# A change to a kernel

A Trainium2 kernel in raw Bass. Each change is traced through the code before it is run; then its result is given, and at the end why.

## The inputs

From the reference program:

~~~python
kernel_name = 'mk_xattn_ffn_d2_seqx_r4_6bf1f6'
~~~

The reference program's inputs, by name, type and shape:

~~~text
x: float32 [16, 128, 512]
ctx_2048: float32 [16, 128, 512]
L0_xattn_Wi: float32 [1536, 16]
L0_xattn_bi: float32 [16]
L0_xattn_Wf: float32 [1536, 16]
L0_xattn_bf: float32 [16]
L0_xattn_ln_scale: float32 [512]
L0_ffn_rms_weight: float32 [512]
L0_ffn_router_w: float32 [512, 8]
L0_ffn_w_gate: float32 [8, 512, 256]
L0_ffn_w_up: float32 [8, 512, 256]
L0_ffn_w_down: float32 [8, 256, 512]
L0_ffn_sw_gate: float32 [512, 256]
L0_ffn_sw_up: float32 [512, 256]
L0_ffn_sw_down: float32 [256, 512]
L1_xattn_q_w: float32 [512, 2048]
L1_xattn_q_b: float32 [2048]
L1_xattn_k_w: float32 [512, 2048]
L1_xattn_k_b: float32 [2048]
L1_xattn_v_w: float32 [512, 2048]
L1_xattn_v_b: float32 [2048]
L1_xattn_ki_w: float32 [512, 2048]
L1_xattn_ki_b: float32 [2048]
L1_xattn_vi_w: float32 [512, 2048]
L1_xattn_vi_b: float32 [2048]
L1_xattn_o_w: float32 [2048, 512]
L1_xattn_o_b: float32 [512]
L1_xattn_nq_s: float32 [2048]
L1_xattn_nkt_s: float32 [2048]
L1_xattn_nki_s: float32 [2048]
L1_ffn_weight: float32 [512, 512]
L1_ffn_bias: float32 [512]
~~~

## The kernel

This version passes the check below. Parts that the changes do not touch are left out, as marked.

~~~python
from contextlib import ExitStack
import numpy as np
import concourse.bass as bass
from concourse import mybir
F32 = mybir.dt.float32
F32R = mybir.dt.float32r
BF16 = mybir.dt.bfloat16
U32 = mybir.dt.uint32
ALU = mybir.AluOpType
ACT = mybir.ActivationFunctionType
AX = mybir.AxisListType.X
P = 128
B, S, D = 16, 128, 512
T = B * S
C = D // P
GB = 4
G = B // GB
N = GB * S
H0, DH0 = 16, 32
E, F = 8, 256
FC = F // P
TILES = 2 * T // P + E - 1
H1, DH1 = 16, 128
INNER = H1 * DH1
FAR = 1e30
FIRST = 1
DEFERRED = [(2, G - 1), (3, G - 1)]
PARKED = 146144
TAIL = (1, G - 1)
TAIL_W, TAIL_V = 119328, 193568
WO, Q_AHEAD = 129760, 195296
PROB = Q_AHEAD + 4 * N * 4
X_LEAD, X_TRAIL = 115232, 59712
KEY_RAW, KEY_SPLIT = 160288, 195104
TAIL_BANKS = [0, 1, 3, 7]
TAIL_IN_HEADS = 3
LAST_LATE = []
LATE_BANKS = [2, 3, 0, 1]
class Own:
    def __init__(self, eng, sem):
        self.eng, self.sem, self.base, self.done, self.i, self.per = eng, sem, 0, 0, 0, 0
    def enter(self, i, per):
        self.base, self.done, self.i, self.per = self.base + self.done, 0, i, per
    def leave(self, trips):
        assert self.done == self.per, (self.done, self.per)
        self.base, self.done, self.i, self.per = self.base + trips * self.per, 0, 0, 0
    def __call__(self, ins):
        ins.then_inc(self.sem, 1)
        self.done += 1
        self.eng.wait_ge(self.sem, self.i * self.per + (self.base + self.done))
class Phase:
    over = []
    def __init__(self, nc, name):
        self.nc, self.name, self.stack, self.sems = nc, name, ExitStack(), []
    def __enter__(self):
        self.stack.__enter__()
        return self
    def __exit__(self, *a):
        self.stack.__exit__(*a)
        Phase.over.append(self.sems)
    @classmethod
    def clear_over(cls, nc):
        for sems in cls.over:
            if sems:
                nc.clear_and_free_semaphores(sems)
        cls.over = []
    def sb(self, name, shape, dt=F32):
        return self.stack.enter_context(self.nc.sbuf_tensor(f"{self.name}_{name}", shape, dt))
    def sem(self, name):
# ... lines 70 to 77 left out
def three_passes(nc, out, lead_l, trail_l, lead_r, trail_r, first, last):
    nc.tensor.matmul(out, lead_l, lead_r, start=first, stop=False)
    nc.tensor.matmul(out, lead_l, trail_r, start=False, stop=False)
    return nc.tensor.matmul(out, trail_l, lead_r, start=False, stop=last)
# ... lines 82 to 120 left out
def values_and_gates(nc, K, M, A, E1, x_split, lead, trail, keep, a, v_dram, tail_dram, split_dram, xn_dram, ct_dram, g_dram):
    with Phase(nc, "values") as ph:
# ... lines 123 to 125 left out
        OF = [(q, g * GB + b) for q, g in FOURS for b in range(GB)]
        UNITS = len(OF)
        OPENS = [OF.index((q, 0)) for q in range(QUADS)] + [UNITS]
# ... lines 129 to 131 left out
        GATES = [20 + (UNITS - 13 - 20) // 3 * g for g in range(G)]
# ... lines 133 to 141 left out
        wl, wt = E1.split[:, :, 0], E1.split[:, :, 1]
# ... lines 143 to 176 left out
        ps = K.ps
# ... lines 178 to 180 left out
        def _(sp):
# ... lines 182 to 204 left out
            def load_g(k):
                sp.dma_start(A.gmax[:, k, :], g_dram[k * 2 * N:(k + 1) * 2 * N].partition_broadcast(P)
                             ).then_inc(A.g_ring[k], 16)
# ... lines 208 to 213 left out
            for u in range(UNITS):
# ... lines 215 to 250 left out
                for g in range(G):
                    if u == GATES[g] + 4:
# ... lines 253 to 255 left out
                        if g == G - 1:
                            for c in range(C):
                                sp.dma_start(A.kT[:, c, :], ct_dram[c, :, 0:N]).then_inc(A.kT_ring[c], 16)
                    if u == GATES[g] + 9:
# ... lines 260 to 262 left out
                        if g == 2:
                            sp.wait_ge(wt_done, QUADS * C)
                            sp.wait_ge(g_stored, 16)
                            load_g(2)
                            load_g(3)
                        if g == G - 1:
                            sp.wait_ge(xT_stored, 16 * G)
                            sp.wait_ge(x_product, G * C)
                            for c in range(2):
                                sp.dma_start(A.q[:, c, :], xn_dram[c, :, 0:N]).then_inc(A.q_ring[c], 16)
                            load_g(0)
                            load_g(1)
# ... lines 275 to 305 left out
        def _(act):
# ... lines 307 to 337 left out
            for u in range(GB, UNITS):
# ... lines 339 to 393 left out
        def _(dve):
# ... lines 395 to 454 left out
            for u in range(GB, UNITS):
# ... lines 456 to 493 left out
        def _(pe):
# ... lines 495 to 576 left out
            for u in range(GB, UNITS):
# ... lines 578 to 590 left out
def tail_unit(nc, ps, split, tail_w, b):
    rows = slice(b * S, (b + 1) * S)
    for c in range(C):
        ins = three_passes(nc, ps[:, TAIL_BANKS[b], :], split[:, 1, 0, c, rows], split[:, 1, 1, c, rows], tail_w[:, 0, c],
                           tail_w[:, 1, c], c == 0, c == C - 1)
    return ins
def heads_and_keys(nc, K, M, A, E1, tail_dram, tail_w, tail_v, ctx_dram, ln_scale, xn_dram, ct_dram, g_dram, split_dram, b_dram, k_dram, rk):
    PER = H0
    PAIRS = PER // 2
# ... lines 600 to 604 left out
    AHEAD = 5
    UNITS = PER * G
# ... lines 607 to 612 left out
    KEY_BANKS = (6, 7, 1)
# ... lines 614 to 620 left out
    with Phase(nc, "heads") as ph:
        sb, sem = ph.sb, ph.sem
        ctx, kT, q, gmax = A.ctx, A.kT, A.q, A.gmax
        loaded_ctx, g_ring, q_ring, kT_ring = A.loaded_ctx, A.g_ring, A.q_ring, A.kT_ring
# ... lines 625 to 643 left out
        split, raw, wl, wt = E1.split, A.raw, A.wl, A.wt
        loaded_w = sem("loaded_w")
        own_dve, own_pool, ctx1_done = sem("own_dve"), sem("own_pool"), sem("ctx1_done")
        qk, masked, dec_done, c_done, pv, h_done = (
            sem("qk"), sem("masked"), sem("dec_done"), sem("c_done"), sem("pv"), sem("h_done"))
# ... lines 649 to 654 left out
        product, key_done, ksq_done, total_done = sem("product"), sem("key_done"), sem("ksq_done"), sem("total_done")
        sums, rk_done = sem("sums"), sem("rk_done")
        csum_done, cmean_done, ht_done, quad_turned = sem("csum_done"), sem("cmean_done"), sem("ht_done"), sem("quad_turned")
        tail_loaded, tail_product, tail_kept = sem("tail_loaded"), sem("tail_product"), sem("tail_kept")
        held_act, held_pool, held_sp = sem("held_act"), sem("held_pool"), sem("held_sp")
        def after(g, n):
            if n < PER:
                return g, n
            return ((g + 1) % G if isinstance(g, int) else within(nc, (g + 1) & (G - 1), G - 1)), n - PER
# ... lines 664 to 667 left out
        def lagging(g, n, step):
            q, m = divmod(n, PER)
            if not isinstance(g, int) or 0 <= (g + q) * PER + m < UNITS:
                step(g + q, m)
        def keys_at(g, n, off, step, first):
            if first and n + off < PER:
# ... lines 674 to 682 left out
        early_agg, early_root, early_ms, early_rms = sem("early_agg"), sem("early_root"), sem("early_ms"), sem("early_rms")
        late_agg, late_root = sem("late_agg"), sem("late_root")
        cut_lead, cut_trail = sem("cut_lead"), sem("cut_trail")
        EARLY = (G - 1) * GB
        block = ph.block()
        ps = K.ps
        @block.sync
        def _(sp):
            def load_ctx(g, b):
                sp.dma_start(ctx[:, b, :], ctx_dram[bass.ds(g * GB + b, 1)].rearrange("b s d -> s (b d)")
                             ).then_inc(loaded_ctx, 16)
            def load_q(g, c):
                sp.dma_start(q[:, c % 2, :], xn_dram[c, :, bass.ds(g * N, N)]).then_inc(q_ring[c % 2], 16)
            def load_kT(g, c):
                sp.dma_start(kT[:, c, :], ct_dram[c, :, bass.ds(g * N, N)]).then_inc(kT_ring[c], 16)
            def load_g(g, k):
                sp.dma_start(gmax[:, k % 4, :], g_dram[bass.ds((g * PAIRS + k) * 2 * N, 2 * N)]
                             .partition_broadcast(P)).then_inc(g_ring[k % 4], 16)
            sp.dma_start(kbias[:], b_dram.rearrange("(h p) -> p h", p=P), allow_slow_non_contiguous=True
                         ).then_inc(kbias_loaded, 16)
            sp.dma_start(lnb[:], ln_scale.partition_broadcast(P)).then_inc(loaded_w, 16)
            def next_raw(g, m):
                u = unit_number(g, m)
                v = FORMED[u] if u in FORMED else u if u < 2 else 0
                if v % 2 and v // 2 + 2 < VISITS // 2:
                    sp.wait_ge(wt_done, v + 1)
                    A.load_raw(sp, (v // 2 + 2) % (PER // 2))
            def body(g, first, last=False):
                for n in range(PER):
                    if not first and not last and n == PER - 2 - LAG:
# ... lines 713 to 734 stand in the diff
                        load_ctx(1, n - 1)
                    if g + 2 < G and n == PER - GB:
                        sp.wait_ge(ctx1_done, g + 2)
                    if g + 2 < G and n >= PER - GB:
                        load_ctx(g + 2, n - PER + GB)
                    if first and LAG <= n < LAG + 2 * C:
                        A.load_split(sp, 1, n - LAG)
                    if n == LAG and last:
                        sp.wait_ge(A.v_stored, 16 * ((H1 // 4 * G - len(DEFERRED)) // 2))
                        for w, at in zip(E1.weights, (0, C * F, 2 * C * F)):
                            rows = w.shape[0] // P
                            sp.dma_start(E1.raw[:, at:at + rows * w.shape[-1]].rearrange("p (c f) -> p c f", c=rows),
                                         w.rearrange("(c p) f -> p c f", p=P)).then_inc(E1.loaded, 16)
                        sp.dma_start(E1.wcol[:], E1.rms.rearrange("(c p) -> p c", p=P), allow_slow_non_contiguous=True
                                     ).then_inc(E1.small_loaded, 16)
                        sp.dma_start(E1.rw[:], E1.router.rearrange("(c p) e -> p c e", p=P)).then_inc(E1.small_loaded, 16)
                    keys_at(g, n, 1, next_raw, first)
            sp.wait_ge(qk, 4)
            load_q(0, 2)
            body(0, True)
            for g in range(1, G - 1):
                body(g, False)
            body(G - 1, False, True)
# ... lines 758 to 772 stand in the diff
            sp.wait_ge(E1.small_loaded, 32)
            for k in range(2):
                sp.wait_ge(raw_loaded[k], 16 * (VISITS // 4))
        def piece(t, b):
            return t[:, b * H0:(b + 1) * H0]
        @block.gpsimd
        def _(pool):
            pool.sem_inc(norm_done, FIRST)
            pool.sem_inc(res_done, FIRST)
            own = Own(pool, own_pool)
            own(nc.gpsimd.memset(ctx1[:, :, :, :, LAST_E:], 1.0))
            def mask(g, n):
                h = n % PER
                pool.wait_ge(g_ring[h // 2 % 4], (g * (PAIRS // 4) + n // 8 + 1) * 16)
                ph.hold(pool, held_pool)
                t = gmax[:, h // 2 % 4, h % 2 * N:(h % 2 + 1) * N].rearrange("p (b s) -> p b s", b=GB)
                nc.gpsimd.affine_select(out=t, in_=t, compare_op=ALU.is_ge, fill=FAR, base=0,
                                        pattern=[[0, GB], [1, S]], channel_multiplier=-1).then_inc(masked, 1)
            def value(g, count, b):
                if b == 0:
                    pool.wait_ge(cmean_done, count + 1)
                    if g > 1:
                        pool.wait_ge(pv, (count - 1) * QUADS)
                ins = nc.gpsimd.tensor_tensor(ctx1[:, half(g), b, :, 0:LAST_E],
                                              ctx[:, b, :].rearrange("p (h e) -> p h e", e=DH0)[:, :, 0:LAST_E],
                                              piece(cmean, b).unsqueeze(2).broadcast_to([P, H0, LAST_E]), ALU.subtract)
                if b == GB - 1:
                    ins.then_inc(ctx1_done, 1)
            def scale(g, b):
                if b == 0:
                    pool.wait_ge(fac_done, g + 1)
                    ph.hold(pool, held_pool)
                ins = nc.gpsimd.tensor_tensor(piece(sq, b), piece(raw_heads(g), b),
                                              piece(small[:, 5], b).unsqueeze(2).broadcast_to([P, H0, DH0]), ALU.mult)
                if b == GB - 1:
                    ins.then_inc(norm_done, 1)
            def weigh(g, b):
                if b == 0:
                    pool.wait_ge(norm_done, FIRST + g + 1)
                    ph.hold(pool, held_pool)
                out = piece(sq, b).rearrange("p h e -> p (h e)")
                ins = nc.gpsimd.tensor_tensor(out, out, lnb[:], ALU.mult)
                if b == GB - 1:
                    ins.then_inc(scale_done, 1)
            def add(g, b):
                if b == 0:
                    pool.wait_ge(scale_done, g + 1)
                    ph.hold(pool, held_pool)
                xg = K.x[:, bass.ds(g * GB + b, 1), :].rearrange("p a d -> p (a d)")
                ins = nc.gpsimd.tensor_tensor(xg, xg, piece(sq, b).rearrange("p h e -> p (h e)"), ALU.add)
                if b == GB - 1:
# ... lines 824 to 830 stand in the diff
                            value(g + 1, g + 1, b)
                    if not first:
                        for at, step in ((8, scale), (10, weigh), (12, add)):
                            if at <= n < at + 2:
                                step(g - 1, 2 * (n - at))
                                step(g - 1, 2 * (n - at) + 1)
            for n in range(2):
                mask(0, n)
            for b in range(GB):
                value(0, 0, b)
            for n in range(2, AHEAD):
                mask(0, n)
            pool.wait_ge(loaded_w, 16)
            body(0, True)
            for g in range(1, G):
                body(g, False)
            pool.wait_ge(E1.loaded, 48)
            pool.wait_ge(product, CLOSES[G - 2] + 1)
            parts = [slice(k * 512, (k + 1) * 512) for k in range(2 * C * F // 512)]
            for k, cols in enumerate(parts):
                nc.gpsimd.tensor_scalar(E1.gate_up[0][:, cols], E1.raw[:, cols], 1.0, None, ALU.mult).then_inc(cut_lead, 1)
                if k:
                    prev = parts[k - 1]
                    pool.wait_ge(cut_lead, k)
                    nc.gpsimd.tensor_tensor(E1.gate_up[1][:, prev], E1.raw[:, prev], E1.gate_up[0][:, prev].bitcast(F32),
                                            ALU.subtract).then_inc(cut_trail, 1)
            pool.wait_ge(cut_lead, len(parts))
            nc.gpsimd.tensor_tensor(E1.gate_up[1][:, parts[-1]], E1.raw[:, parts[-1]],
                                    E1.gate_up[0][:, parts[-1]].bitcast(F32), ALU.subtract).then_inc(cut_trail, 1)
            pool.wait_ge(cut_trail, len(parts))
            Phase.clear_over(nc)
        @block.scalar
        def _(act):
            nc.scalar.activation(K.scrap[:], K.ones[:, 0:1], ACT.Exp)
            def exp(g, n, first):
                act.wait_ge(masked, g * PER + n + 1)
                if not (first and n < 2):
                    act.wait_ge(c_done, g * PER + n - 1)
                ph.hold(act, held_act)
                g1, h = after(g, n)
                for b in range(GB):
                    ins = nc.scalar.activation(dec[:, n % 2, b], gmax[:, h // 2 % 4, h % 2 * N + b * S:h % 2 * N + (b + 1) * S],
                                               ACT.Exp, scale=-1.0,
                                               bias=M.nat[:, 0, bass.ds(g1, 1), b, h:h + 1].rearrange("p a h -> p (a h)"))
                ins.then_inc(dec_done, 1)
# ... lines 876 to 883 left out
                rows = slice(part * 2 * H0, (part + 1) * 2 * H0)
                nc.scalar.activation(sq[:, rows], raw_heads(g)[:, rows, :], ACT.Square).then_inc(sq_done, 1)
            def deviation(g):
                act.wait_ge(var_done, g + 1)
                nc.scalar.activation(small[:, 4], small[:, 3], ACT.Sqrt, bias=K.eps6[:, 0:1]).then_inc(std_done, 1)
            def weight_lead(g, m):
                u = unit_number(g, m)
                if u in FORMED:
                    v = FORMED[u]
                    act.wait_ge(product, LAST_OF[v - 2] + 1)
                    A.weight_lead(act, KEYS[FIRST_OF[v]][0], v // 4)
            def keep_key(g, m):
                u = unit_number(g, m)
                if isinstance(g, int) and u == 0:
                    act.wait_ge(kbias_loaded, 16)
                act.wait_ge(product, u + 1)
                if from_unit(g, m, 2):
                    act.wait_ge(key_stored[m % 2], (g * (PER // 2) + m // 2) * 16)
                ph.hold(act, held_act)
                h, of, _ = KEYS[u]
                nc.scalar.activation(key[:, m % 2, :], ps[:, KEY_BANKS[u % 3], :], ACT.Identity, bias=kbias[:, h:h + 1]
                                     ).then_inc(key_done, 1)
                if from_unit(g, m, 2):
                    act.wait_ge(total_done, u - 1)
                ph.hold(act, held_act)
                nc.scalar.activation(ksq[:, m % 2, :], ps[:, KEY_BANKS[u % 3], :], ACT.Square, bias=kbias[:, h:h + 1]
                                     ).then_inc(ksq_done, 1)
                act.wait_ge(key_done, u + 1)
                ph.hold(act, held_act)
                act.dma_start(k_dram[h, :, of * N:(of + 1) * N], key[:, m % 2, :]).then_inc(key_stored[m % 2], 16)
# ... lines 914 to 920 stand in the diff
                            row_sums(g - 1)
                        if n == 4 or n == 5:
                            square(g - 1, n - 4)
                        if n == 7:
                            deviation(g - 1)
            exp(0, 0, True)
            exp(0, 1, True)
            body(0, True)
            for g in range(1, G):
                body(g, False)
            last = G - 1
            for m in range(PER - LAG, PER + 1):
                if m < PER - LAG + 2:
                    weight_lead(last, m + 1)
                keep_key(last, m - 1)
                if m == PER - LAG:
                    row_sums(last)
                if m == PER - LAG + 1:
                    weight_lead(last, m + 2)
                    square(last, 0)
                    square(last, 1)
                    act.wait_ge(early_agg, 1)
                    nc.scalar.activation(K.rstd[:, 0:EARLY], K.mv[:, 0:EARLY, 1], ACT.Sqrt, bias=K.eps5[:, 0:1]
                                         ).then_inc(early_root, 1)
                if m == PER - LAG + 3:
                    deviation(last)
                if m == PER:
                    act.wait_ge(early_ms, 1)
                    nc.scalar.activation(msq[:], msq[:], ACT.Sqrt, bias=K.eps6[:, 0:1]).then_inc(early_rms, 1)
            def keep_tail(b):
                act.wait_ge(tail_product, b + 1)
                if b == 0:
# ... lines 953 to 966 stand in the diff
                act.wait_ge(key_stored[k], 16 * (UNITS // 2))
        @block.vector
        def _(dve):
            own = Own(dve, own_dve)
            def decayed(g, n, first):
                dve.wait_ge(qk, g * PER + n // 4 * 4 + 4)
                dve.wait_ge(dec_done, g * PER + n + 1)
                if not (first and n < RING):
                    dve.wait_ge(pv, g * QUADS + n // 4)
                nc.vector.scalar_tensor_tensor(cmat[:, n % RING].rearrange("p b s -> p (b s)"), ps[:, 2 + n % 4, :],
                                               DH0 ** -0.5, dec[:, n % 2].rearrange("p b s -> p (b s)"),
                                               ALU.mult, ALU.mult).then_inc(c_done, 1)
            def divisor(g):
                dve.wait_ge(abs_done, g + 1)
                own(nc.vector.tensor_tensor(small[:, 1], small[:, 0],
                                            M.nat[:, 1, bass.ds(g, 1)].rearrange("p a b h -> p (a b h)"), ALU.max))
                own(nc.vector.tensor_scalar(small[:, 1], small[:, 1], 1e-6, None, ALU.add))
                own(nc.vector.reciprocal(small[:, 1], small[:, 1]))
            def context_sum(g, b):
                if b == 0:
                    dve.wait_ge(loaded_ctx, (g + 1) * GB * 16)
                    if g:
                        dve.wait_ge(ctx1_done, g)
                nc.vector.tensor_reduce(piece(cmean, b), ctx[:, b, :].rearrange("p (h e) -> p h e", e=DH0), AX, ALU.add
                                        ).then_inc(csum_done, 1)
                if b == GB - 1:
                    dve.wait_ge(csum_done, (g + 1) * GB)
                    nc.vector.tensor_scalar(cmean[:], cmean[:], 1.0 / DH0, None, ALU.mult).then_inc(cmean_done, 1)
            def gather(g, c):
                dve.wait_ge(pv, g * QUADS + c + 1)
# ... lines 997 to 1008 left out
                if part:
                    own(ins)
                    nc.vector.tensor_scalar(raw_heads(g)[:, :, LAST_E], small[:, 2], -1.0, None, ALU.mult).then_inc(centred, 1)
            def variance(g, part):
                dve.wait_ge(sq_done, 2 * g + part + 1)
                rows = slice(part * 2 * H0, (part + 1) * 2 * H0)
                ins = nc.vector.tensor_reduce(small[:, 3, rows], sq[:, rows], AX, ALU.add)
                if part:
                    own(ins)
                    own(nc.vector.scalar_tensor_tensor(small[:, 3], small[:, 3], 1.0 / DH0, small[:, 1], ALU.mult, ALU.mult))
                    nc.vector.tensor_tensor(small[:, 3], small[:, 3], small[:, 1], ALU.mult).then_inc(var_done, 1)
            def factor(g):
                dve.wait_ge(std_done, g + 1)
                own(nc.vector.reciprocal(small[:, 4], small[:, 4]))
                nc.vector.tensor_tensor(small[:, 5], small[:, 4], small[:, 1], ALU.mult).then_inc(fac_done, 1)
            def weight_trail(g, m):
                u = unit_number(g, m)
                if u in FORMED:
                    v = FORMED[u]
                    A.weight_trail(dve, v, KEYS[FIRST_OF[v]][0])
            def add_square(g, m):
                dve.wait_ge(ksq_done, unit_number(g, m) + 1)
                u = unit_number(g, m)
                of = KEYS[u][1]
                t = total[:, of * N:(of + 1) * N]
                if u == OPENS[of]:
                    nc.vector.tensor_copy(t, ksq[:, m % 2, :]).then_inc(total_done, 1)
                else:
                    dve.wait_ge(total_done, unit_number(g, m))
                    nc.vector.tensor_tensor(t, t, ksq[:, m % 2, :], ALU.add).then_inc(total_done, 1)
            def body(g, first):
# ... lines 1040 to 1046 stand in the diff
                        elif not first:
                            quad(g - 1, QUADS - 1)
                    at = n - (7 if first else 3)
                    if g + 1 < G and at in (0, 1):
                        context_sum(g + 1, 2 * at)
                        context_sum(g + 1, 2 * at + 1)
                    keys_at(g, n, 1, weight_trail, first)
                    keys_at(g, n, -1, add_square, first)
                    if not first:
                        if n == 1:
                            divisor(g - 1)
                        if n == 1 or n == 2:
                            close(g - 1, n - 1)
                        if n == 5 or n == 6:
                            variance(g - 1, n - 5)
                        if n == 7:
                            factor(g - 1)
                        if n >= PER - GB // 2:
                            if n == PER - GB // 2:
                                dve.wait_ge(res_done, FIRST + g)
                            for b in range(2):
                                row_stats.batch((g - 1) * GB + 2 * (n - PER + GB // 2) + b)
            for b in range(GB):
                context_sum(0, b)
            decayed(0, 0, True)
            body(0, True)
            for g in range(1, G):
                body(g, False)
            last = G - 1
            def finish(m):
                if m + 1 < PER:
                    weight_trail(last, m + 1)
                add_square(last, m - 1)
            finish(PER - LAG)
            quad(last, QUADS - 1)
            divisor(last)
            finish(PER - LAG + 1)
            close(last, 0)
            close(last, 1)
            weight_trail(last, PER - LAG + 3)
# ... lines 1087 to 1090 left out
            variance(last, 0)
            add_square(last, PER - LAG + 1)
            variance(last, 1)
# ... lines 1094 to 1099 left out
            factor(last)
            dve.wait_ge(fac_done, G)
            for b in range(GB):
                r = slice(b * H0, (b + 1) * H0)
                ins = nc.vector.tensor_tensor(sq[:, r, :], raw_heads(last)[:, r, :],
# ... lines 1105 to 1109 left out
            xg = K.x[:, last * GB:, :]
            own(nc.vector.tensor_tensor(xg, xg, out, ALU.add))
            for b in range(last * GB, B):
# ... lines 1113 to 1117 left out
            for b in range(last * GB, B):
# ... lines 1119 to 1123 left out
        def _(pe):
            def scores(g, n, first):
                c = n // 4
                pe.wait_ge(kT_ring[c % C], (g + c // C + 1) * 16)
                pe.wait_ge(q_ring[c % 2], (g * (C // 2) + c // 2 + 1) * 16)
                if not (first and n < 4):
                    pe.wait_ge(c_done, g * PER + n)
                for b in range(GB):
                    for j in range(4):
                        r, s = slice(32 * j, 32 * j + 32), slice(b * S, (b + 1) * S)
                        ins = nc.tensor.matmul(ps[:, 2 + j, s], kT[r, c % C, s], q[r, c % 2, s], start=True, stop=True)
                        if b == GB - 1:
                            ins.then_inc(qk, 1)
            def outputs(g, c):
                if c == 0:
                    pe.wait_ge(ctx1_done, g + 1)
                if g or c:
                    pe.wait_ge(h_done, g * QUADS + c)
                pe.wait_ge(c_done, g * PER + 4 * c + 4)
                for b in range(GB):
                    for j in range(4):
                        ins = nc.tensor.matmul(ps[32 * j:32 * j + 32, 0, b * S:(b + 1) * S], ctx1[:, half(g), b, 4 * c + j, :],
                                               cmat[:, j, b, :], start=True, stop=True)
                ins.then_inc(pv, 1)
            def turn_heads(g, c):
                pe.wait_ge(ht_done, g * QUADS + c + 1)
                for b in range(GB):
                    ins = nc.tensor.transpose(ps[:, 0, b * P:(b + 1) * P], hT[:, b * S:(b + 1) * S], K.ident[:])
                ins.then_inc(quad_turned, 1)
            def keys(g, m):
                u = unit_number(g, m)
                h, of, v = KEYS[u]
                if u == OPENS[of]:
                    pe.wait_ge(split_loaded, (of + 1) * 2 * C * 16)
                pe.wait_ge(wt_done, v + 1)
                if u >= 3:
                    pe.wait_ge(ksq_done, u - 2)
                part = lambda k, c: split[:, of % 2, k, c, :]
                for c in range(C):
                    ins = three_passes(nc, ps[:, KEY_BANKS[u % 3], :], wl[:, v % 2, c, :], wt[:, v % 2, c, :], part(0, c),
                                       part(1, c), c == 0, c == C - 1)
                ins.then_inc(product, 1)
            def body(g, first):
# ... lines 1167 to 1173 stand in the diff
            scores(0, 0, True)
            body(0, True)
            for g in range(1, G):
                body(g, False)
            for m in range(PER - LAG, PER):
                keys(G - 1, m)
# ... lines 1180 to 1192 stand in the diff
    with Phase(nc, "mlstm") as ph:
        M, A = Gates(), Ahead()
        M.nat = ph.sb("nat", [P, 2, G, GB, H0])
        A.ctx, A.kT = ph.sb("ctx", [P, GB, D]), ph.sb("kT", [P, C, N])
        A.q, A.gmax = ph.sb("q", [P, 2, N]), ph.sb("gmax", [P, 4, 2 * N])
        A.out = E1.raw[:, 0:4 * GB * DH1].rearrange("p (k b d) -> p k b d", k=4, b=GB)
        A.v_stored = ph.sem("v_stored")
        A.loaded_ctx = ph.sem("loaded_ctx")
        A.g_ring = [ph.sem(f"g_ring{k}") for k in range(4)]
        A.q_ring = [ph.sem(f"q_ring{k}") for k in range(2)]
        A.kT_ring = [ph.sem(f"kT_ring{c}") for c in range(C)]
        A.raw = nc.alloc_sbuf_tensor_at("key_raw", [P, 2, C, 2 * P], F32, offset=KEY_RAW)
        A.wl = nc.alloc_sbuf_tensor_at("key_lead", [P, 2, C, P], F32R, offset=KEY_SPLIT)
        A.wt = nc.alloc_sbuf_tensor_at("key_trail", [P, 2, C, P], F32R, offset=KEY_SPLIT + 2 * C * P * 4)
        A.raw_loaded = [ph.sem("raw_loaded0"), ph.sem("raw_loaded1")]
        A.split_loaded, A.wl_done, A.wt_done = ph.sem("split_loaded"), ph.sem("wl_done"), ph.sem("wt_done")
        def load_raw(sp, pair):
            sp.dma_start(A.raw[:, pair % 2], a["L1_xattn_ki_w"][:, pair * 2 * P:(pair + 1) * 2 * P].rearrange(
                "(c p) n -> p c n", p=P)).then_inc(A.raw_loaded[pair % 2], 16)
        def load_split(sp, g, part):
            k, c = divmod(part, C)
            half = g % 2 if isinstance(g, int) else within(nc, g & 1, 1)
            sp.dma_start(E1.split[:, bass.ds(half, 1), k, c].rearrange("p a n -> p (a n)").bitcast(F32),
                         split_dram[k, c, :, bass.ds(g * N, N)]).then_inc(A.split_loaded, 16)
        def weight_lead(act, m, loads):
            act.wait_ge(A.raw_loaded[m // 2 % 2], (loads + 1) * 16)
            nc.scalar.activation(A.wl[:, m % 2], A.raw[:, m // 2 % 2, :, (m % 2) * P:(m % 2 + 1) * P], ACT.Copy
                                 ).then_inc(A.wl_done, 1)
        def weight_trail(dve, v, m):
            dve.wait_ge(A.wl_done, v + 1)
# ... lines 1223 to 1228 left out
        heads_and_keys(nc, K, M, A, E1, tail_dram, tail_w, tail_v, a["ctx_2048"], a["L0_xattn_ln_scale"], xn_dram, ct_dram, g_dram, split_dram,
# ... lines 1230 to 1237 left out
    both = sb("both", [P, B, E])
    number = sb("number", [P, B, E])
    tile_number = sb("tile_number", [P, TILES + 1, E])
    tile_size = sb("tile_size", [P, E, B])
    before = sb("before", [P, P])
# ... lines 1243 to 1337 left out
def first_ffn_operands(outer, inner, a):
# ... lines 1339 to 1342 left out
    E1.split = inner.sb("split", [P, 2, 2, C, N], F32R)
    E1.gate_up = [E1.split[:, 0, k].rearrange("p c n -> p (c n)") for k in range(2)]
# ... lines 1345 to 1349 left out
def turned_and_shared(nc, K, R, E1, tail_w, tail_v, v_dram, lead, trail, normal, logits, rows_dram, gate_up_dram, rk, rk_dram):
# ... lines 1351 to 1353 left out
    with Phase(nc, "shared") as ph:
        sb, sem = ph.sb, ph.sem
        wl, wt = E1.gate_up
        down_l, down_t = (E1.split[:, 1, 0].rearrange("p c n -> p (c n)")[:, k * FC * D:(k + 1) * FC * D] for k in range(2))
# ... lines 1358 to 1366 left out
        tail_product, tail_kept, tail_stored = sem("tail_product"), sem("tail_kept"), sem("tail_stored")
        zeros = E1.split[:, 1, 1, 0].bitcast(F32)
# ... lines 1369 to 1376 left out
        ps = K.ps
# ... lines 1378 to 1384 left out
        def _(sp):
            sp.dma_start(rk_dram.rearrange("(b s) -> s b", s=S), rk[:], allow_slow_non_contiguous=True
                         ).then_inc(rk_stored, 16)
            sp.wait_ge(tail_kept, GB - TAIL_IN_HEADS)
# ... lines 1389 to 1407 left out
        def _(pool):
            pool.wait_ge(tail_product, GB - TAIL_IN_HEADS)
            nc.gpsimd.memset(zeros, 0.0).then_inc(zeros_done, 1)
        @block.scalar
        def _(act):
# ... lines 1413 to 1431 left out
            first, rest = slice(0, 1), slice(1, C)
            for b in range(TAIL_IN_HEADS, GB):
                act.wait_ge(tail_product, b - TAIL_IN_HEADS + 1)
                nc.scalar.activation(tail_v[:, :, b, :], ps[:, TAIL_BANKS[b], :].rearrange("p (h e) -> p h e", h=4), ACT.Copy
# ... lines 1436 to 1438 left out
            for g in range(2, G):
                keep_across(g - 2)
                turned_rows(g, first)
# ... lines 1442 to 1540 left out
        def _(pe):
# ... lines 1542 to 1602 left out
            for b in range(TAIL_IN_HEADS, GB):
                tail_unit(nc, ps, E1.split, tail_w, b).then_inc(tail_product, 1)
            turn_rows(0, slice(0, C))
            pe.wait_ge(tail_kept, GB - TAIL_IN_HEADS)
# ... lines 1607 to 1620 left out
def routed_experts(nc, K, R, E1, rows_dram, hid_dram, y_dram, weights, parked, parked_raw, ct_dram, v_w):
# ... lines 1622 to 1627 left out
    with Phase(nc, "routed") as ph:
# ... lines 1629 to 1666 left out
        ps = K.ps
# ... lines 1668 to 1743 left out
        def _(pool):
# ... lines 1745 to 1778 left out
            last = slice((G - 1) * N, G * N)
            parts = [[ct_dram[c, :, last] for c in range(C)]]
# ... lines 1781 to 2033 left out
def queries(nc, K, R, A, L, parked, wo, q_ahead, prob, y_dram, w_dram, b_dram, q_dram, v_dram, rstd, tern_w, tern_dram):
    W2 = 2 * P
    FIRST_HEADS = 8
# ... lines 2037 to 2039 left out
    with Phase(nc, "queries") as ph:
# ... lines 2041 to 2074 left out
        kcol_done, kn_done, scores, row_done, max_done, exp_done, sum_done, prob_done = (
            sem("kcol_done"), sem("kn_done"), sem("scores"), sem("row_done"), sem("max_done"), sem("exp_done"),
# ... lines 2077 to 2082 left out
        ps = K.ps
# ... lines 2084 to 2090 left out
        UNITS = [(h, g) for g in range(G) for h in range(FIRST_HEADS)]
        UNITS += [(h, g) for h in range(FIRST_HEADS, H1 - 4) for g in range(G)]
        UNITS += [(h, g) for g in range(G) for h in range(H1 - 4, H1)]
        KN, SCORED, PEAKS, EXPS, DIVIDED = {54: 0, 55: 1}, {57: 0, 58: 1}, {58: 0, 59: 1}, {59: 0, 62: 1}, {62: 0}
        ROOTED = 56
        SUMMED = {len(UNITS) - 4 * (G - 1 - g) + 2: g for g in range(G - 1)}
        PAIRS = H1 // 2
        CUTS = {}
        for g in range(G - 1):
            through = max(u for u, (h, of) in enumerate(UNITS) if of == g) + 1
            CUTS[through], CUTS[through + 1] = (4 * g, 4 * g + 1), (4 * g + 2, 4 * g + 3)
        LAST = [max(u for u, (h, g) in enumerate(UNITS) if h // 2 == p) for p in range(PAIRS)]
# ... lines 2103 to 2106 left out
        def _(sp):
# ... lines 2108 to 2129 left out
            for u, (h, g) in enumerate(UNITS):
# ... lines 2131 to 2146 left out
                if u == 50:
                    sp.wait_ge(tern_stored, 16)
                    load_ahead(2)
                    sp.wait_ge(wt_done, 2 * PAIRS)
# ... lines 2151 to 2163 left out
        def _(pool):
# ... lines 2165 to 2172 left out
            for p in range(EARLY, PAIRS):
# ... lines 2174 to 2186 left out
        def _(act):
# ... lines 2188 to 2222 left out
            for u, (h, g) in enumerate(UNITS):
# ... lines 2224 to 2262 left out
        def _(dve):
# ... lines 2264 to 2303 left out
            def add_square(u):
                h, g = UNITS[u]
# ... lines 2306 to 2309 left out
                else:
                    dve.wait_ge(total_done, max(v for v in range(u) if UNITS[v][1] == g) + 1)
# ... lines 2312 to 2321 left out
            for u in range(len(UNITS)):
# ... lines 2323 to 2349 left out
                if u in PEAKS:
                    j = PEAKS[u]
                    dve.wait_ge(scores, j + 1)
# ... lines 2353 to 2386 left out
        def _(pe):
# ... lines 2388 to 2411 left out
            def group_sums(g):
                pe.wait_ge(total_done, max(v for v, unit in enumerate(UNITS) if unit[1] == g) + 1)
# ... lines 2414 to 2417 left out
            for u, (h, g) in enumerate(UNITS):
# ... lines 2419 to 2449 left out
                if u in SCORED:
# ... lines 2451 to 2456 left out
                    ins.then_inc(scores, 1)
# ... lines 2458 to 2474 left out
def attend_and_last(nc, K, A, L, wo, q_ahead, prob, q_dram, k_dram, v_dram, rq, rk_dram, tern_dram, out):
# ... lines 2476 to 2478 left out
    with Phase(nc, "attend") as ph:
# ... lines 2480 to 2497 left out
        q_ring = [sem(f"q_ring{j}") for j in range(4)]
# ... lines 2499 to 2504 left out
        kn_done, scores, max_done, exp_done, sum_done, prob_done = (
            sem("kn_done"), sem("scores"), sem("max_done"), sem("exp_done"), sem("sum_done"), sem("prob_done"))
# ... lines 2507 to 2536 left out
        ps = K.ps
        @block.sync
        def _(sp):
            def load_q(it, j):
                g, h = group(it), quad_of(it) * 4 + j
                sp.dma_start(q[:, j, :], q_dram[bass.ds(h, 1), :, bass.ds(g * N, N)].rearrange("h p t -> (h p) t")
                             ).then_inc(q_ring[j], 16)
# ... lines 2544 to 2555 left out
            def loads(it):
                for j in range(4):
# ... lines 2558 to 2561 left out
                    if not (isinstance(i, int) and i == 0):
                        sp.wait_ge(scores, (i - 1) * 4 + m + 1)
                        ph.hold(sp, held_sp)
                        load_q(i, m)
# ... lines 2566 to 2580 left out
            sp.wait_ge(scores, (IT - 2) * 4 + 4)
            load_q(IT - 1, 3)
# ... lines 2583 to 2587 left out
            sp.wait_ge(scores, IT * 4)
# ... lines 2589 to 2669 left out
        def _(dve):
            for first in (acc_done, ot_done,):
                dve.sem_inc(first, FIRST)
# ... lines 2673 to 2684 left out
            def peak(it, j):
                n = it * 4 + j
                dve.wait_ge(scores, n + 1)
# ... lines 2688 to 2779 left out
        def _(pe):
            pe.sem_inc(final, FIRST)
            pe.sem_inc(scores, OPENED)
            def n_before(it, j):
                return not isinstance(it, int) or it * 4 + j >= 2
            def score(it, j):
                if not (isinstance(it, int) and it == 0):
                    pe.wait_ge(q_ring[j], it * 16)
# ... lines 2788 to 2793 left out
                ins.then_inc(scores, 1)
# ... lines 2795 to 2881 left out
def two_layers(nc, a, out):
# ... lines 2883 to 2895 left out
    tail_w = nc.alloc_sbuf_tensor_at("tail_w", [P, 2, C, N], F32R, offset=TAIL_W)
# ... lines 2897 to 2902 left out
    with ExitStack() as stack:
# ... lines 2904 to 2910 left out
        K.ps = stack.enter_context(nc.psum_tensor("banks", [P, 8, 512], F32))
# ... lines 2912 to 2918 left out
        with Phase(nc, "of_ffn") as outer:
            with Phase(nc, "of_shared") as inner:
                E1 = first_ffn_operands(outer, inner, a)
                mlstm(nc, K, E1, x_split, a, tail_dram, tail_w, tail_v, v_dram, split_dram, ct_dram, k_dram, rk)
                with Phase(nc, "of_x1") as ph:
                    lead, trail = operands(ph)
                    normal, logits = ph.sb("normal", [P, B, D]), ph.sb("logits", [P, B, E])
                    turned_and_shared(nc, K, R, E1, tail_w, tail_v, v_dram, lead, trail, normal, logits, rows_dram, routed_weights, rk, rk_dram)
# ... lines 2927 to 2958 left out
~~~

## The check

Each version is built for the chip and then run in the instruction-level simulator with its race detector on. The run must end, and the outputs must be finite and agree with the reference within bounds. A version can fail by a data race, a semaphore race, a deadlock, NaN or inf, wrong values, a read of memory that it has not written, or a refusal by the build. The simulator fills memory that was never written with NaN and refuses most reads of bytes that still belong to an earlier tile.

## Change 1, to the kernel above

~~~diff
--- before.py
+++ after.py
@@ -713,22 +713,20 @@
                         sp.wait_ge(product, CLOSES[g - 1] + 1)
                         for part in range(2 * C):
                             A.load_split(sp, g + 1, part)
-                    if n % 2 == 0:
+                    if n % 2 == 0 and (n // 2 < PAIRS - 4 or not last):
                         k = n // 2
                         sp.wait_ge(dec_done, g * PER + n + 2)
                         ph.hold(sp, held_sp)
-                        load_g(g if k < PAIRS - 4 else after(g, PER)[0], (k + 4) % PAIRS)
-                    if n % 4 == 2:
+                        load_g(g if k < PAIRS - 4 else g + 1, (k + 4) % PAIRS)
+                    if n % 4 == 2 and (n < 4 or not last):
                         c = n // 4
                         sp.wait_ge(qk, g * PER + n + 6)
                         ph.hold(sp, held_sp)
-                        load_q(g if c == 0 else after(g, PER)[0], (c + 3) % C)
-                        load_kT(after(g, PER)[0], (c + 1) % C) if c < C - 1 else None
-                    if n == 0:
-                        if first:
-                            load_kT(1, 0)
-                        else:
-                            load_kT(after(g, PER)[0], 0)
+                        load_q(g if c == 0 else g + 1, (c + 3) % C)
+                        if c < C - 1 and not last:
+                            load_kT(g + 1, c + 1)
+                    if n == 0 and not last:
+                        load_kT(g + 1, 0)
                     if first and n == 1:
                         sp.wait_ge(ctx1_done, 1)
                     if first and 1 <= n <= GB:
@@ -758,15 +756,15 @@
             for m in range(PER - LAG + 1, PER):
                 next_raw(G - 1, m)
             for k in range(4):
-                sp.wait_ge(g_ring[k], 16 * (G * PAIRS // 4 + 1))
-            sp.wait_ge(masked, UNITS + AHEAD)
-            sp.wait_ge(dec_done, UNITS + 2)
+                sp.wait_ge(g_ring[k], 16 * (G * PAIRS // 4))
+            sp.wait_ge(masked, UNITS)
+            sp.wait_ge(dec_done, UNITS)
             for k in range(2):
                 sp.dma_start(tail_w[:, k].bitcast(F32), tail_dram[k].rearrange("c p n -> p c n")).then_inc(tail_loaded, 16)
             for k in range(2):
-                sp.wait_ge(q_ring[k], 16 * (G * C // 2 + 2 - k))
+                sp.wait_ge(q_ring[k], 16 * (G * C // 2))
             for c in range(C):
-                sp.wait_ge(kT_ring[c], 16 * (G + 1))
+                sp.wait_ge(kT_ring[c], 16 * G)
             sp.wait_ge(loaded_ctx, 16 * GB * G)
             sp.wait_ge(split_loaded, 2 * C * 16 * G)
             sp.wait_ge(loaded_w, 16)
@@ -824,7 +822,8 @@
                     ins.then_inc(res_done, 1)
             def body(g, first):
                 for n in range(PER):
-                    mask(g, n + AHEAD)
+                    if n + AHEAD < PER or g + 1 < G:
+                        mask(g, n + AHEAD)
                     at = n - (9 if first else 5)
                     if g + 1 < G and 0 <= at < 3:
                         for b in ((0,), (1, 2), (3,))[at]:
@@ -914,7 +913,8 @@
             def body(g, first):
                 for n in range(PER):
                     keys_at(g, n, 1, weight_lead, first)
-                    exp(g, n + 2, first)
+                    if n + 2 < PER or g + 1 < G:
+                        exp(g, n + 2, first)
                     keys_at(g, n, -1, keep_key, first)
                     if not first:
                         if n == 1:
@@ -953,14 +953,12 @@
                     act.wait_ge(wt_done, VISITS)
                 nc.scalar.activation(tail_v[:, :, b, :], ps[:, TAIL_BANKS[b], :].rearrange("p (h e) -> p h e", h=4), ACT.Copy
                                      ).then_inc(tail_kept, 1)
-            keep_tail(0)
+            for b in range(TAIL_IN_HEADS):
+                keep_tail(b)
             act.wait_ge(sums, 1)
             nc.scalar.activation(rk[:], ps[:, 2, 0:B], ACT.Sqrt, scale=1.0 / INNER, bias=K.eps6[:, 0:1]).then_inc(rk_done, 1)
-            keep_tail(1)
             act.wait_ge(late_agg, 1)
             nc.scalar.activation(K.rstd[:, EARLY:], K.mv[:, EARLY:, 1], ACT.Sqrt, bias=K.eps5[:, 0:1]).then_inc(late_root, 1)
-            for b in range(2, TAIL_IN_HEADS):
-                keep_tail(b)
             act.wait_ge(late_root, 1)
             act.wait_ge(tail_kept, TAIL_IN_HEADS)
             for k in range(2):
@@ -1040,7 +1038,8 @@
                 for n in range(PER):
                     if n % 4 == 3:
                         gather(g, n // 4)
-                    decayed(g, n + 1, first)
+                    if n + 1 < PER or g + 1 < G:
+                        decayed(g, n + 1, first)
                     if n % 4 == 0:
                         if n:
                             quad(g, n // 4 - 1)
@@ -1167,7 +1166,8 @@
                 for n in range(PER):
                     keys_at(g, n, 0, keys, first)
                     if n % 4 == 2:
-                        scores(g, n + 2, first)
+                        if n + 2 < PER or g + 1 < G:
+                            scores(g, n + 2, first)
                         outputs(g, n // 4)
                     if n % 4 == 3:
                         turn_heads(g, n // 4)
@@ -1180,13 +1180,13 @@
             pe.wait_ge(tail_loaded, 32)
             pe.wait_ge(h_done, G * QUADS)
             tail_unit(nc, ps, split, tail_w, 0).then_inc(tail_product, 1)
+            for b in range(1, TAIL_IN_HEADS):
+                tail_unit(nc, ps, split, tail_w, b).then_inc(tail_product, 1)
             pe.wait_ge(total_done, UNITS)
             for b in range(B):
                 ins = nc.tensor.matmul(ps[:, 2, b:b + 1], total[:, b * S:(b + 1) * S], K.ones[:, 0:1],
                                        start=True, stop=True)
             ins.then_inc(sums, 1)
-            for b in range(1, TAIL_IN_HEADS):
-                tail_unit(nc, ps, split, tail_w, b).then_inc(tail_product, 1)
 def mlstm(nc, K, E1, x_split, a, tail_dram, tail_w, tail_v, v_dram, split_dram, ct_dram, k_dram, rk):
     xn_dram = nc.dram_tensor("xn_turned", [C, P, T], F32).ap()
     g_dram = nc.dram_tensor("running_max", [H0 * T], F32).ap()
~~~

### Trace

1. Hunks in order.
 - SP body: for the last group it drops the gmax loads at k >= 4, the q loads past n = 2, and all kT loads. `after(g, PER)[0]` becomes `g + 1`.
 - SP tail: lower counts on `g_ring`, `masked`, `dec_done`, `q_ring` and `kT_ring` around the `tail_w` load.
 - Pool: `mask` is guarded.
 - ACT: `exp` is guarded, and `keep_tail(1)` and `keep_tail(2)` move ahead of the `sums` and `late_agg` work.
 - DVE: `decayed` is guarded.
 - PE: `scores` is guarded, and tail units 1 and 2 (banks `TAIL_BANKS[1] = 1` and `TAIL_BANKS[2] = 3`) move ahead of `pe.wait_ge(total_done, UNITS)`.

2. Gmax counts. G = 4, PER = 16, PAIRS = 8, UNITS = 64. The earlier phase loads k = 0..3. Groups 0 to 2 each load k = 4..7 of their own group and 0..3 of the next. Group 3 loads only 4..7, at n = 0, 2, 4, 6. Each ring gets 1 + 3*2 + 1 = 8 loads, or 128, and the wait is `16 * (G * PAIRS // 4)` = 128. The counts match.

3. Q counts. There are two loads beforehand plus `load_q(0, 2)`. Groups 0 to 2 each load (g, 3), (g+1, 0), (g+1, 1) and (g+1, 2). Group 3 loads (3, 3) under `n < 4`. The total is 2 + 1 + 12 + 1 = 16, so 8 per ring and 128, equal to `16 * (G * C // 2)`.
 The last reader, quad 3 of group 3, waits on `q_ring[1]` for (3*2 + 1 + 1)*16 = 128, which arrives.

4. kT counts. One load per chunk comes before, then three through groups 0 to 2, giving 4 per ring and 64 = `16 * G`. In a middle group g = 1, chunk 0 for group 2 is issued at n = 0, and chunks 1, 2, 3 at n = 2, 6, 10 behind `qk` waits, as before. For g <= 2, `after(g, 16)` gave (g+1, 0), so the replacement names the same group.

5. Masks and exponentials. Pool makes 5 masks before the bodies, 48 in groups 0 to 2, and 11 in group 3 (n = 0..10), so 64. ACT makes 2 + 48 + 14 = 64. SP waits for 64 of each. Does any remaining wait want 65 or more?
 - In group 3 at n = 6, SP wants `dec_done` 48 + 8 = 56.
 - Its `qk` wait at n = 2 is 48 + 8 = 56.
 - `exp(3, 15)` waits `masked` 64 and `c_done` 62.
 Nothing printed wants more.

6. DVE and PE. `decayed` runs 1 + 48 + 15 = 64 times, so `c_done` ends at 64. `outputs(3, 3)` waits 48 + 12 + 4 = 64. `scores` runs for n + 2 = 4, 8, 12 in group 3, and the last valid quad, n = 12, is issued at n = 10. At n = 14 only `scores` is skipped and `outputs` still runs. Total `qk` is 64, and `decayed(3, 15)` waits 48 + 12 + 4 = 64. There is no starvation here.

7. Could `tail_w` now land over live data? Bytes 119328 to 135712 are overwritten by two DMAs. They wait for all 64 masks and all 64 exponentials, which covers gmax and its Pool and ACT accesses. What sits there exactly cannot be formed from printed lines, since several allocations are left out. The q and kT waits come after the load, so an overlap with those cannot be judged either.

8. Bank 0, tail unit 0. The last `turn_heads` output is read by DVE's quad, and `pe.wait_ge(h_done, G * QUADS)` stands before the tail. The body of `gather`/`quad` is left out, but `outputs` uses `h_done` to guard reuse of bank 0. That access is unchanged.

9. Bank 3, tail unit 2. Its former users are the scores for j = 1, read by `decayed`. `outputs(3, 3)` on PE has waited `c_done` 64, so every score read is finished. The removed wrap-around scores no longer write it. This placement is ordered without the `total_done` wait.

10. Bank 1, tail unit 1. `KEY_BANKS = (6, 7, 1)` and `keys` writes `KEY_BANKS[u % 3]`. The last units are 61 (bank 7), 62 (62 % 3 = 2, bank 1) and 63 (bank 6). ACT reads bank 1 twice for unit 62 in `keep_key`: the Identity into `key`, then the Square that raises `ksq_done` to 63. What makes PE wait for that Square?
 - `keys` for u = 63 waits `ksq_done` >= u - 2 = 61, which covers units 0 to 60 only.
 - `tail_loaded` 32 comes from SP after `masked`, `dec_done`, `g_ring` and the printed raw-load waits on `wt_done`. None follows unit 62's Square.
 - `h_done` 16 comes from DVE's `quad(last, QUADS - 1)`, placed after `finish(PER - LAG)`, whose square is for m = PER - LAG - 1. ACT's tail loop reaches `m == PER - LAG + 3`, where `deviation(last)` must run, so LAG >= 3 and this covers at most m = 12, unit 60.
 - `wt_done` for the last visit comes from weight leads. ACT's tail loop issues those before `keep_key(last, 14)`, which belongs to m = 15.

11. Before the change, `pe.wait_ge(total_done, UNITS)` stood between tail unit 0 and tail unit 1. `add_square` for unit 63 waits `ksq_done` 64, so that wait ordered both ACT reads of bank 1 before the write. The diff puts tail unit 1 above it, and `tail_unit` itself contains no wait.

12. Does the time taken by keys(63) and tail unit 0 order it? Those are 12 + 12 matmuls, so ACT would often be finished. But `keep_key` for unit 62 may also be held by `key_stored` (a DMA) and `total_done`, and duration is no dependency. The Trainium skill's PSUM page says engines must be semaphore-guarded per bank and quadrant, and that an engine pair meeting there raises a collision. PE writes all 128 partitions of bank 1 and ACT reads the same ones.

13. ACT's new order. `keep_tail(1)` and `keep_tail(2)` wait `tail_product` 2 and 3, which PE raises before waiting on `total_done`. DVE's `total_done` needs from ACT only work that stands before `keep_tail`. So there is no cycle among the printed lines. Bank 2 for `sums` is disjoint from banks 0, 1 and 3.

14. Weighing. The prefetch trimming balances in every count. The fault is the tail write of bank 1 against ACT's reads of key unit 62, with no happens-before path in the printed lines. A race detector should report it before any value is compared. Finite, even correct, values are likely on the simulated schedule, so a data race is the forecast.

Verdict before the run: it fails with a data race (chance of passing: 7 in 100).

### Result

The version failed with a data race.

~~~text
PsumBankConflict: PSUM bank conflict (core 0): Activation READ(banks) and the earlier PE WRITE(banks) both use PSUM bank 1, partitions 0-31, and nothing orders them: the earlier instruction is PE instruction #2209 and engine Activation is only synchronized with PE instructions through #2180.
Prior Instruction I-6237 :  PE Matmult out=[dt.float32@banks_set+512:[[4096, 128], [1, 512]]] in=[dt.float32r@tail_w_51_set+2560:[[4096, 128], [1, 512]], dt.float32r@of_shared_split_set+4736:[[8192, 128], [1, 128]]] start_tensor_calc=False stop_tensor_calc=False tile_size=(128, 128) tile_position=(0, 0) 
Current Instruction I-3826 : ACT Activation out=[dt.float32@heads_key_set:[[1024, 128], [1, 512]]] in=[dt.float32@banks_set+512:[[4096, 128], [1, 512]], dt.float32@heads_kbias_set+6:[[16, 128], [1, 1]], 1, 0] func=ActivationFunctionType.Identity  update:S[heads_key_done]++1
~~~

## Trying a fix

Step 10 found this. The message's later PE write to `banks_set+512`, instruction #2209, is tail unit 1; ACT's Identity, `kbias` column 6, is `keep_key` for unit 62, synchronized only through #2180. Bank 1 needs `ksq_done` 63 before tail unit 1; banks 0 and 3 are already guarded.

~~~diff
--- before.py
+++ after.py
@@ -1181,4 +1181,5 @@
             pe.wait_ge(h_done, G * QUADS)
             tail_unit(nc, ps, split, tail_w, 0).then_inc(tail_product, 1)
+            pe.wait_ge(ksq_done, UNITS - 1)
             for b in range(1, TAIL_IN_HEADS):
                 tail_unit(nc, ps, split, tail_w, b).then_inc(tail_product, 1)
~~~

Unit 62's Square raises `ksq_done` to 63 after the Identity, and PE now waits for it before bank 1. ACT reaches that Square before any `keep_tail`, and it depends only on earlier products and sums, so no cycle arises. The earlier tail units still precede `total_done`. What remains is the earlier write of `tail_v`, whose neighbours in SBUF stand in left-out lines, and the unseen overlap under `tail_w`. Chance of passing: 80 in 100.

The patched version passed the check.

The run confirms that PE's wait for `ksq_done` 63 lets the version pass, trimmed loads and lowered counts included; it was not run on a chip. The patch cures the fault. It puts tail unit 2 behind ACT's reads of unit 62 as well; bank 3 did not need the wait.

"the message's later PE write" is wrong: the message says "the earlier PE WRITE". "depends only on earlier products and sums" omits the `key_stored` wait on a DMA. "banks 0 and 3 are already guarded" leans, for bank 0, on the left-out `quad`.

## Why change 1 failed

The rule that decides the case, from the message and the Trainium skill's PSUM page, is that two engines on one bank and quadrant must be ordered. Before the change, `pe.wait_ge(total_done, UNITS)` stood above tail unit 1 and supplied that order. On a chip an overlap raises `PSUM_COLLISION`, and a late read takes tail sums as keys.

The trace in hindsight. The forecast was right. Steps 10 and 11 decided it.

Step 14 is false where it says that correct values are likely on the simulated schedule; nothing printed speaks against finite ones. The message has ACT reading bank 1 after a matmul of tail unit 1 had been taken as earlier, so key unit 62 was likely read overwritten. Step 12's "ACT would often be finished" did not hold in this run.

The counts in steps 2 to 6 recount correctly. Steps 7, 8 and 10 lean on left-out allocations and on the unprinted `quad`. The patched version keeps the trimmed loads and lowered waits, so the check accepts those. It does not test bank 3 alone, since tail unit 2 follows the added wait in PE's order; step 9's argument from `c_done` 64 stands on the printed lines.

To carry over. When PSUM work is moved above a semaphore wait, list for each bank and quadrant it touches the last access, read or write, by each other engine, by running the bank rotation to its final units, and check that the remaining waits, direct or through another engine, cover each of them.
